# A change to a kernel

A Trainium2 kernel in Tile. Each change is traced through the code before it is run; then its result is given, and at the end why.

## The inputs

From the reference program:

~~~python
kernel_name = 'mk_decoder_preln_d1_seqx_r8_5eba38'
~~~

The reference program's inputs, by name, type and shape:

~~~text
x: float32 [2, 256, 512]
ctx_4096: float32 [2, 512, 512]
L0_attn_norm_w: float32 [512]
L0_attn_in_proj_w: float32 [18560, 512]
L0_attn_conv_w: float32 [10240, 4]
L0_attn_conv_b: float32 [10240]
L0_attn_dt_bias: float32 [128]
L0_attn_A_log: float32 [128]
L0_attn_Dp: float32 [128]
L0_attn_gnorm_w: float32 [8192]
L0_attn_out_proj_w: float32 [512, 8192]
L0_xattn_x1_scale: float32 [1]
L0_xattn_x1_zp: float32 [1]
L0_xattn_x2_scale: float32 [1]
L0_xattn_x2_zp: float32 [1]
L0_ffn_W: float32 [512, 512]
L0_ffn_b: float32 [512]
L0_ffn_A: float32 [512, 32]
L0_ffn_Bmat: float32 [32, 512]
L0_ffn_LiMEs: float32 [8, 32]
~~~

## The kernel

This version passes the check below. Parts that the changes do not touch are left out, as marked.

~~~python
from contextlib import ExitStack
import concourse.bass as bass
import concourse.tile as tile
from concourse import bass_isa, mybir
from concourse._compat import with_exitstack
F32 = mybir.dt.float32
AF = mybir.ActivationFunctionType
ALU = mybir.AluOpType
AX = mybir.AxisListType
PSUM = bass.MemoryType.PSUM
P = 128
NB = 2
NT = 4
T = NT * P
S = T // NB
D = 512
KD = D // P
NG = 8
GJ = 8
HD = 64
DI = NG * GJ * P
NE = 8
RANK = 32
NA = T // 2
NR = T + NB * P
WARMUP = 20
ROUND = 12582912.0
GATE0, HID0, B0, C0, DT0 = 0, 64, 128, 136, 144
def power(nc, pool, var, n, name):
    r0 = pool.tile([P, n], F32, tag="rs_r0", name=f"r0_{name}")
    ex = pool.tile([P, n], F32, tag="rs_ex", name=f"ex_{name}")
    nc.gpsimd.memset(ex[:], -0.5)
    nc.gpsimd.tensor_tensor(r0[:], var, ex[:], ALU.pow)
    return r0
def newton(nc, pool, out, r0, var, n, name):
    t0 = pool.tile([P, n], F32, tag="rs_t0", name=f"t0_{name}")
    nc.vector.tensor_tensor(t0[:], r0[:], r0[:], ALU.mult)
    nc.vector.tensor_tensor(t0[:], t0[:], var, ALU.mult)
    nc.vector.tensor_scalar(t0[:], t0[:], -0.5, 1.5, ALU.mult, ALU.add)
    nc.vector.tensor_tensor(out, r0[:], t0[:], ALU.mult)
# ... lines 41 to 66 left out
):
    nc = tc.nc
    manual = {mybir.EngineType.PE, mybir.EngineType.Pool, mybir.EngineType.DVE, mybir.EngineType.Activation}
    ctx.enter_context(tc.manual_schedule(engines=manual))
    const = ctx.enter_context(tc.tile_pool(name="const", bufs=1))
    wpool = ctx.enter_context(tc.tile_pool(name="weights", bufs=4))
    small = ctx.enter_context(tc.tile_pool(name="small", bufs=2))
    loaded = []
    def load_w(*rows, name):
        w = wpool.tile([P, 2, KD, P], F32, tag="w", name=name)
        if rows[1] == rows[0] + 1:
            ins = nc.sync.dma_start(out=w[:], in_=in_w[rows[0] : rows[0] + 2].rearrange("r p k o -> p r k o"))
        else:
            for n, r in enumerate(rows):
                ins = nc.sync.dma_start(out=w[:, n], in_=in_w[r])
        loaded.append(ins)
        return w
    acc = const.tile([P, NT, D], F32, name="acc")
# ... lines 85 to 87 left out
    ones = const.tile([P, P], F32, name="ones")
    ramp = const.tile([P, P], F32, name="ramp")
    ident = const.tile([P, P], F32, name="ident")
    nw = const.tile([P, KD], F32, name="nw")
    nc.sync.dma_start(out=nw[:], in_=norm_w)
    dtb = const.tile([P, 1], F32, name="dtb")
    alog = const.tile([P, 1], F32, name="alog")
    cw = const.tile([P, 80, 4], F32, name="cw")
    cb = const.tile([P, 80], F32, name="cb")
    gw = const.tile([P, NG * GJ], F32, name="gw")
    dsk = const.tile([P, NG * GJ], F32, name="dsk")
    sc = const.tile([P, 4], F32, name="sc")
    rsc = const.tile([P, 4], F32, name="rsc")
    hT = const.tile([P, KD, T], F32, name="hT")
    dt = const.tile([P, NT, P], F32, name="dt")
    dram = ctx.enter_context(tc.tile_pool(name="scratch", bufs=1, space=bass.MemoryType.DRAM))
    decays = dram.tile([P, NR], F32, name="decays")
    kvq = dram.tile([NB * 2, P, 2, D], F32, name="kvq")
    main = ctx.enter_context(ExitStack())
    ps_y = main.enter_context(tc.tile_pool(name="ps_y", bufs=1, space=PSUM))
    ps_misc = main.enter_context(tc.tile_pool(name="ps_misc", bufs=1, space=PSUM))
    ps_seed = main.enter_context(tc.tile_pool(name="ps_seed", bufs=1, space=PSUM))
    ps_out = main.enter_context(tc.tile_pool(name="ps_out", bufs=1, space=PSUM))
    pool = main.enter_context(tc.tile_pool(name="main", bufs=2))
    proj = ctx.enter_context(ExitStack())
    ps_proj = proj.enter_context(tc.tile_pool(name="ps_proj", bufs=2, space=PSUM))
    seed = ps_seed.tile([P, T], F32, tag="seed", name="seed")
    nc.vector.memset(ones[:], 1.0)
    nc.vector.tensor_tensor_scan(ramp[:], ones[:], ones[:], 0.0, ALU.mult, ALU.add)
    rowno = ps_misc.tile([P, P], F32, tag="misc", name="rowno")
    nc.tensor.matmul(rowno[:], ramp[0:1, :], ones[0:1, :], start=True, stop=True)
    nc.vector.tensor_tensor(ident[:], rowno[:], ramp[:], ALU.is_equal)
    warmup = ps_out.tile([P, P], F32, tag="po", name="warmup")
    for n in range(WARMUP):
        nc.tensor.matmul(warmup[:], ones[:], ones[:], start=True, stop=True)
    with ExitStack() as first:
        pro = first.enter_context(tc.tile_pool(name="pro", bufs=1))
        wdt = pool.tile([P, KD, P], F32, tag="conv", name="wdt")
        nc.sync.dma_start(out=wdt[:], in_=in_w[DT0])
        for to, of in ((dtb, dt_bias.rearrange("(h o) -> h o", o=1)), (alog, a_log.rearrange("(h o) -> h o", o=1))):
            nc.sync.dma_start(out=to[:], in_=of)
        mv = small.tile([P, NT, 2], F32, name="mv", bufs=1)
        for t in range(NT):
            st = pro.tile([P, 6], F32, tag="st", name=f"st_{t}", bufs=2)
            nc.vector.bn_stats(st[:], acc[:, t, :])
            nc.vector.bn_aggr(mv[:, t, :], st[:])
        both = pro.tile([P, NT], F32, name="both")
        nc.vector.tensor_scalar(both[:], mv[:, :, 1], 1.0 + 1e-5, 1e-10, ALU.mult, ALU.add)
        rboth = pro.tile([P, NT], F32, name="rboth")
        r0 = pro.tile([P, NT], F32, name="r0_both")
# ... lines 138 to 140 left out
        xh = [wpool.tile([P, 2, D], F32, tag="w", name=f"xh_{n}") for n in range(2)]
        pts = []
        for b in range(NB):
# ... lines 144 to 148 left out
            if b == 0:
                halves = [
                    ps.tile([P, 2, S], F32, tag=tag, name=f"pt_0_{tag}")[:]
                    for ps, tag in ((ps_misc, "misc"), (ps_y, "py"))
                ]
            else:
                halves = [
                    ps_proj.tile([P, 2, T], F32, tag="xy", name=f"pt_1_{h}")[:, 0, :].rearrange("p (k s) -> p k s", k=2)
# ... lines 157 to 164 left out
        pdt = ps_out.tile([P, T], F32, tag="po", name="pdt")
# ... lines 166 to 174 left out
        nega = pro.tile([P, 1], F32, name="nega")
        nc.scalar.activation(nega[:], alog[:], AF.Exp)
        nc.vector.tensor_scalar(nega[:], nega[:], -1.0, None, ALU.mult)
        soft0, soft1, soft2 = (
            wpool.tile([P, 4 * T], F32, tag="wo", name=f"soft_{n}", bufs=3) for n in range(3)
# ... lines 180 to 183 left out
        nc.scalar.activation(e, e, AF.Exp, scale=-1.0)
# ... lines 185 to 190 left out
        nc.scalar.activation(within, dth, AF.Exp, scale=nega[:])
        zeros = pro.tile([P, P], F32, name="zeros")
# ... lines 193 to 205 left out
    def dt_by_tokens():
        ptd = ps_y.tile([P, NT, P], F32, tag="py", name="ptd")
        for t in range(NT):
            nc.tensor.transpose(ptd[:, t, :], dth[:, t * P : (t + 1) * P], ident[:])
        nc.vector.tensor_copy(dt[:], ptd[:])
    res = {}
    def residual(n):
        if n == 0:
            res["var"] = small.tile([P, NT], F32, name="vare", bufs=1)
            nc.vector.tensor_scalar(res["var"][:], mv[:, :, 1], 1e-5, None, ALU.add)
            res["r0"] = power(nc, small, res["var"][:], NT, "l0")
        elif n == 1:
            res["rstd"] = small.tile([P, NT], F32, name="rstd_l0", bufs=1)
            newton(nc, small, res["rstd"][:], res["r0"], res["var"][:], NT, "l0")
        else:
            t = n - 2
            x1 = pool.tile([P, D], F32, tag="conv", name=f"x1_{t}")
            nc.vector.tensor_scalar(
                x1[:], acc[:, t, :], mv[:, t, 0:1], res["rstd"][:, t : t + 1], ALU.subtract, ALU.mult
            )
            nc.gpsimd.tensor_tensor(acc[:, t, :], acc[:, t, :], x1[:], ALU.add)
    def quantise(n):
        b, m = divmod(n, 2)
        w = wpool.tile([P, 2, D], F32, tag="w", name=f"kvin_{n}")
        nc.sync.dma_start(
            out=w[:], in_=ctx_kv[b, 2 * m * P : (2 * m + 2) * P].rearrange("(k p) n -> p k n", p=P)
        )
        yield
        nc.scalar.activation(w[:], w[:], AF.Relu, bias=sc[:, 3:4], scale=rsc[:, 2:3])
        yield
        nc.vector.tensor_scalar(w[:], w[:], 255.0, ROUND, ALU.min, ALU.add)
        nc.vector.tensor_scalar(w[:], w[:], ROUND, sc[:, 3:4], ALU.subtract, ALU.subtract)
        nc.sync.dma_start(out=kvq[n], in_=w[:])
        yield
# ... lines 240 to 243 left out
    hs = const.tile([P, 4, KD // 2, S], F32, name="hs")
    t1, t2, t3, t4 = (hs[:, n] for n in range(4))
    def sum_inputs():
        nc.gpsimd.tensor_tensor(t1, h00, h01, ALU.subtract)
        nc.gpsimd.tensor_tensor(t2, h11, t1, ALU.add)
        nc.gpsimd.tensor_tensor(t3, h11, h01, ALU.subtract)
        nc.gpsimd.tensor_tensor(t4, t2, h10, ALU.subtract)
    def project(pp, w):
        for k in range(KD):
            nc.tensor.matmul(pp, w[:, k, :], hT[:, k, :], start=(k == 0), stop=(k == KD - 1))
    def multiply(out, w, h):
        for k in range(KD // 2):
            nc.tensor.matmul(out, w[:, k, :], h[:, k, :], start=(k == 0), stop=(k == KD // 2 - 1))
    def by_batch(ap):
        return ap.rearrange("p (b s) -> p b s", b=NB)
    class Conv:
        def __init__(self, dst, pv, c, name):
            self.dst, self.pv, self.c = dst, pv, c
            self.a = pool.tile([P, T], F32, tag="conv", name=f"conv_{name}")
            nc.scalar.activation(
                by_batch(self.a[:]), pv, AF.Identity, bias=cb[:, c : c + 1], scale=cw[:, c, 3:4]
            )
        def taps(self):
            av, pv, c = by_batch(self.a[:]), self.pv, self.c
            for d in range(1, 4):
                nc.vector.scalar_tensor_tensor(
                    av[:, :, d:],
                    pv[:, :, : S - d],
                    cw[:, c, 3 - d : 4 - d],
                    av[:, :, d:],
                    ALU.mult,
                    ALU.add,
                )
        def finish(self):
            self.taps()
            nc.scalar.activation(self.dst, self.a[:], AF.Silu)
    class Tile:
        def __init__(self, c):
            self.c, self.plain = c, c <= GJ
            self.lT, self.mT = [], []
    def load_tile(c):
        z = Tile(c)
        z.w = wpool.tile([P, 2, KD, P], F32, tag="w", name=f"w_{c}")
        for n, r in enumerate((HID0 + c, GATE0 + c)):
            loaded.append(nc.sync.dma_start(out=z.w[:, n], in_=in_w[r]))
        z.dec = load_decays(c)
        return z
    def sum_weights(z):
        if not z.plain:
            a11, a12, a21, a22 = (z.w[:, r, h, :] for r in range(2) for h in (lo, hi))
            s = pool.tile([P, 3, KD // 2, P], F32, tag="ws", name=f"ws_{z.c}")
            s1, s2, s4 = (s[:, n] for n in range(3))
            s3 = a21
            nc.gpsimd.tensor_tensor(s1, a21, a22, ALU.add)
            nc.gpsimd.tensor_tensor(s2, s1, a11, ALU.add)
            nc.gpsimd.tensor_tensor(s3, a21, a11, ALU.add)
            nc.gpsimd.tensor_tensor(s4, s2, a12, ALU.add)
            z.a11, z.a12, z.a22, z.s1, z.s2, z.s3, z.s4 = a11, a12, a22, s1, s2, s3, s4
    def begin(z):
        z.xy = ps_proj.tile([P, 2, T], F32, tag="xy", name=f"xy_{z.c}")
        if z.plain:
            for n in range(2):
                project(z.xy[:, n, :], z.w[:, n])
            return
        z.halves = [z.xy[:, n, half] for n in range(2) for half in (slice(0, S), slice(S, T))]
        x0, x1, y0, y1 = z.halves
        multiply(x0, z.a11, h00)
        multiply(x1, z.s2, t2)
        multiply(y0, z.s1, t1)
        multiply(y1, z.s3, t3)
    def copy_first(z):
        if not z.plain:
            z.u = pool.tile([P, 2, S], F32, tag="u", name=f"u_{z.c}")
            nc.scalar.copy(z.u[:, 0], z.halves[0])
    def sum_begun(z):
        if not z.plain:
            z.v = pool.tile([P, 2, S], F32, tag="v", name=f"v_{z.c}", bufs=1)
            _, x1, _, y1 = z.halves
            u0, u1 = z.u[:, 0], z.u[:, 1]
            y = z.xy[:, 1, :].rearrange("p (n s) -> p n s", n=2)
            nc.vector.tensor_tensor(u1, x1, u0, ALU.subtract)
            nc.vector.tensor_tensor(z.v[:], y, z.u[:, 1:2].to_broadcast([P, 2, S]), ALU.subtract)
            nc.vector.tensor_tensor(u1, z.v[:, 0], y1, ALU.add)
    def complete(z):
        if not z.plain:
            _, x1, y0, y1 = z.halves
            multiply(x1, z.a12, h10)
            multiply(y0, z.s4, h11)
            multiply(y1, z.a22, t4)
    def sum_complete(z):
        if not z.plain:
            x1 = z.halves[1]
            y = z.xy[:, 1, :].rearrange("p (n s) -> p n s", n=2)
            nc.vector.tensor_tensor(x1, x1, z.u[:, 0], ALU.add)
            nc.vector.tensor_tensor(y, y, z.v[:], ALU.add)
    def start_conv(z):
        z.hid = pool.tile([P, T], F32, tag="hid", name=f"hid_{z.c}", bufs=2)
        flat = z.xy[:].rearrange("p n s -> p (n s)")
        z.conv = Conv(z.hid[:], by_batch(flat[:, 0:T] if z.plain else flat[:, S : S + T]), z.c, f"h_{z.c}")
    def gates(z, half):
        if half == 0:
            z.gate = pool.tile([P, T], F32, tag="gate", name=f"gate_{z.c}", bufs=2)
        cols = slice(half * S, (half + 1) * S)
        if not z.plain:
            nc.scalar.activation(z.gate[:, cols], (z.halves[3], z.u[:, 1])[half], AF.Silu, scale=-1.0)
        elif half == 0:
            nc.scalar.activation(z.gate[:], z.xy[:, 1, :], AF.Silu)
    def load_bc(g):
        return load_w(B0 + g, C0 + g, name=f"wbc_{g}")
    def project_state(g, n, wbc, pp):
        tag = ("bT", "cT")[n]
        project(pp, wbc[:, n])
        sT = pool.tile([P, T], F32, tag=tag, name=f"{tag}_{g}", bufs=1)
        return sT, Conv(sT[:], by_batch(pp), 64 + 8 * n + g, f"{tag}_{g}")
    def project_b(g, wbc):
        return project_state(g, 0, wbc, ps_out.tile([P, T], F32, tag="po", name=f"b_{g}")[:])
    def project_c(g, wbc):
        ps, tag = (ps_out, "po") if g == 1 else (ps_misc, "misc")
        return project_state(g, 1, wbc, ps.tile([P, T], F32, tag=tag, name=f"c_{g}")[:])
    def inside(g, bT, cT):
        pcb = ps_misc.tile([P, NT, P], F32, tag="misc", name=f"pcb_{g}")
        for t in range(NT):
            tok = slice(t * P, (t + 1) * P)
            nc.tensor.matmul(pcb[:, t, :], bT[:, tok], cT[:, tok], start=True, stop=True)
        inner = pool.tile([P, NT + NB, P], F32, tag="inner", name=f"inner_{g}")
        nc.scalar.copy(inner[:, 0:NT, :], pcb[:])
        return inner
    def between(g, bT, cT, inner, bank):
        ps, tag = bank
        pcr = ps.tile([P, NB, P], F32, tag=tag, name=f"pcr_{g}")
        for b in range(NB):
            tok0 = slice(b * S, b * S + P)
            tok1 = slice(b * S + P, (b + 1) * S)
            nc.tensor.matmul(pcr[:, b, :], bT[:, tok0], cT[:, tok1], start=True, stop=True)
        nc.scalar.copy(inner[:, NT : NT + NB, :], pcr[:])
    def load_decays(c):
        decs = []
        for n in range(2):
            dec = pool.tile([P, NR], F32, tag="dec", name=f"dec_{c}_{n}", bufs=5)
            loads.append(
                nc.sync.dma_start(out=dec[:], in_=decays[2 * c + n].partition_broadcast(P))
            )
            decs.append(dec)
        return decs
    def by_tokens(z):
        c = z.c
        pht = ps_misc.tile([P, NT, 2, HD], F32, tag="misc", name=f"pht_{c}")
        for t in range(NT):
            nc.tensor.transpose(
                pht[:, t].rearrange("p h d -> p (h d)"), z.hid[:, t * P : (t + 1) * P], ident[:]
            )
        z.hc = pool.tile([P, NT, 2, HD], F32, tag="hc", name=f"hc_{c}", bufs=2)
        nc.vector.tensor_tensor(
            z.hc[:],
            pht[:],
            dt[:, :, 2 * c : 2 * c + 2].unsqueeze(3).to_broadcast([P, NT, 2, HD]),
            ALU.mult,
        )
    def decayed(z, n):
        dec = z.dec[n]
        lT = pool.tile([P, NT + NB, P], F32, tag="lT", name=f"lT_{z.c}_{n}", bufs=4)
        nc.vector.tensor_tensor_scan(
            lT[:, 0:NT, :].rearrange("p t i -> p (t i)"), dec[:, 0:T], seed[:], 0.0, ALU.mult, ALU.add
        )
        for b in range(NB):
            nc.scalar.mul(lT[:, NT + b, :], dec[:, T + b * P : T + (b + 1) * P], lT[:, 2 * b, P - 1 : P])
        z.lT.append(lT)
    def weighted(z, n, inner):
        m = pool.tile([P, NT + NB, P], F32, tag="mT", name=f"mT_{z.c}_{n}", bufs=4)
        nc.gpsimd.tensor_tensor(m[:], z.lT[n][:], inner[:], ALU.mult)
        z.mT.append(m)
    def heads(z):
        z.py = ps_y.tile([P, T], F32, tag="py", name=f"py_{z.c}")
# ... lines 417 to 427 left out
    def gated(z, sqsum, yw):
        c, hid, gate, py = z.c, z.hid, z.gate, z.py
        y = pool.tile([P, T], F32, tag="y", name=f"y_{c}", bufs=1)
        nc.vector.scalar_tensor_tensor(
            py[:], hid[:], dsk[:, c : c + 1], py[:], ALU.mult, ALU.add
        )
        nc.vector.tensor_tensor(y[:], py[:], gate[:], ALU.mult)
        if c % GJ == 0:
            nc.scalar.activation(sqsum[:], y[:], AF.Square)
        else:
            sq = pool.tile([P, T], F32, tag="sq", name=f"sq_{c}", bufs=1)
            nc.scalar.activation(sq[:], y[:], AF.Square)
            nc.gpsimd.tensor_tensor(sqsum[:], sqsum[:], sq[:], ALU.add)
        nc.scalar.mul(yw, y[:], gw[:, c : c + 1])
    def norm(o):
        g = o.g
        pss = ps_misc.tile([P, NT], F32, tag="misc", name=f"pss_{g}")
        for t in range(NT):
            nc.tensor.matmul(
                pss[:, t : t + 1], o.sqsum[:, t * P : (t + 1) * P], ones[:, 0:1], start=True, stop=True
            )
        var = small.tile([P, NT], F32, tag="var", name=f"var_{g}")
        nc.vector.tensor_scalar(var[:], pss[:], 1.0 / (GJ * P), 1e-5, ALU.mult, ALU.add)
        def middle():
            o.r0 = power(nc, small, var[:], NT, f"g{g}")
        def end():
            o.rstd = small.tile([P, NT], F32, tag="rstd", name=f"rstd_{g}")
            newton(nc, small, o.rstd[:], o.r0, var[:], NT, f"g{g}")
        return middle, end
    class Out:
        def __init__(self, g):
            self.g, self.plain = g, g == NG - 1
            self.yw, self.wo, self.s1, self.t1, self.banks = [], [], [], [], []
    def new_yw(o):
        o.yw.append(pool.tile([P, 2, T], F32, tag="yw", name=f"yw_{o.g}_{len(o.yw)}", bufs=8))
    def left(o, r, h):
        return [w[:, h, r * S : (r + 1) * S] for w in o.yw]
    def right(o, h, n):
        cols = slice(n * (D // 2), (n + 1) * (D // 2))
        return [w[:, i, h, cols] for w in o.wo for i in range(2)]
    def load_wo(o):
        for m in range(2):
            w = wpool.tile([P, 2, 2, D], F32, tag="wo", name=f"wo_{o.g}_{m}", bufs=3)
            r0 = (o.g * GJ + 4 * m) * P
            nc.sync.dma_start(
                out=w[:], in_=out_w[r0 : r0 + 4 * P].rearrange("(i h p) o -> p i h o", p=P, h=2)
            )
            o.wo.append(w)
    def sum_s1s3(o, k):
        w = o.yw[k]
        s1 = pool.tile([P, S], F32, tag="s1", name=f"s1_{o.g}_{k}", bufs=5)
        nc.gpsimd.tensor_tensor(s1[:], w[:, 0, S:T], w[:, 1, S:T], ALU.add)
        nc.gpsimd.tensor_tensor(w[:, 0, S:T], w[:, 0, 0:S], w[:, 0, S:T], ALU.subtract)
        o.s1.append(s1[:])
    def sum_s2(o, k):
        w = o.yw[k]
        nc.gpsimd.tensor_tensor(w[:, 0, 0:S], o.s1[k], w[:, 0, 0:S], ALU.subtract)
    def sum_s4(o, k):
        w = o.yw[k]
        nc.gpsimd.tensor_tensor(w[:, 1, 0:S], w[:, 1, 0:S], w[:, 0, 0:S], ALU.subtract)
    def sum_t1(o, m):
        w = o.wo[m]
        t1 = pool.tile([P, 2, S], F32, tag="t1", name=f"t1_{o.g}_{m}")
        nc.gpsimd.tensor_tensor(t1[:], w[:, :, 0, S:D], w[:, :, 0, 0:S], ALU.subtract)
        o.t1.append(t1)
    def sum_t2(o, m):
        w = o.wo[m]
        nc.gpsimd.tensor_tensor(w[:, :, 0, 0:S], w[:, :, 1, S:D], o.t1[m][:], ALU.subtract)
    def sum_t3(o, m):
        w = o.wo[m]
        nc.gpsimd.tensor_tensor(w[:, :, 0, S:D], w[:, :, 1, S:D], w[:, :, 0, S:D], ALU.subtract)
    def sum_t4(o, m):
        w = o.wo[m]
        nc.gpsimd.tensor_tensor(w[:, :, 1, 0:S], w[:, :, 0, 0:S], w[:, :, 1, 0:S], ALU.subtract)
    usual_sums = {
        4 - GJ: [(sum_s1s3, 0)],
        6 - GJ: [(sum_s1s3, 1)],
        0: [(sum_s1s3, 2)],
        2: [(sum_s1s3, 3), (sum_t1, 0), (sum_t1, 1)],
        3: [(sum_s2, 0), (sum_s2, 1), (sum_s2, 2), (sum_s2, 3), (sum_t2, 0), (sum_t2, 1)],
        4: [(sum_t3, 0), (sum_t3, 1)],
# ... lines 509 to 511 left out
    turns_of_sums = [usual_sums] * (NG - 1)
    def block(o, lhs, rhs, name):
        o.po = ps_out.tile([P, 2, S], F32, tag="po", name=f"{name}_{o.g}")
        for t in range(2):
            for k in range(GJ // 2):
                nc.tensor.matmul(
                    o.po[:, t, :], lhs[k][:, t * P : (t + 1) * P], rhs[k], start=(k == 0), stop=(k == GJ // 2 - 1)
                )
    def add_block(o, r, n):
        cols = slice(n * (D // 2), (n + 1) * (D // 2))
        for t in range(2):
            tt = 2 * r + t
            nc.vector.scalar_tensor_tensor(
                acc[:, tt, cols], o.po[:, t, :], o.rstd[:, tt : tt + 1], acc[:, tt, cols], ALU.mult, ALU.add
            )
    def seventh(o, m):
        sub, add = ALU.subtract, ALU.add
        early = o.g == NG - 2
        if m == 0:
            block(o, left(o, 0, 0), right(o, 0, 0), "m1")
            o.u = pool.tile([P, 2, S], F32, tag="ou", name=f"ou_{o.g}", bufs=1)
            nc.scalar.copy(o.u[:], o.po[:])
        elif m == 1:
            block(o, left(o, 0, 1), right(o, 1, 0), "m2")
            middle, end = norm(o)
            nc.vector.tensor_tensor(o.po[:], o.po[:], o.u[:], add)
            middle()
            return lambda: (end(), add_block(o, 0, 0))
        elif m == 2:
            block(o, left(o, 0, 0), right(o, 0, 0), "m6")
            nc.vector.tensor_tensor(o.u[:], o.po[:], o.u[:], add)
            if early:
                nc.vector.tensor_tensor(o.u4[:], o.u4[:], o.u[:], add)
        elif m == 3:
            block(o, o.s1, [t[:, i] for t in o.t1 for i in range(2)], "m5")
            o.u4 = pool.tile([P, 2, S], F32, tag="ou4", name=f"ou4_{o.g}", bufs=1)
            if early:
                nc.scalar.copy(o.u4[:], o.po[:])
            else:
                nc.vector.tensor_tensor(o.u4[:], o.po[:], o.u[:], add)
        elif m == 4:
            block(o, left(o, 1, 0), right(o, 0, 1), "m7")
            nc.vector.tensor_tensor(o.u[:], o.po[:], o.u[:], add)
            nc.vector.tensor_tensor(o.po[:], o.po[:], o.u4[:], add)
            add_block(o, 1, 1)
        elif m == 5:
            block(o, left(o, 0, 1), right(o, 1, 1), "m3")
            nc.vector.tensor_tensor(o.po[:], o.po[:], o.u4[:], add)
            add_block(o, 0, 1)
        else:
            block(o, left(o, 1, 1), right(o, 1, 0), "m4")
            nc.vector.tensor_tensor(o.po[:], o.u[:], o.po[:], sub)
            add_block(o, 1, 0)
        return lambda: None
    def project_out(o, t, tiles):
        for j in tiles:
            nc.tensor.matmul(
                o.banks[t],
                o.yw[j // 2][:, j % 2, t * P : (t + 1) * P],
                o.wo[j // 4][:, j // 2 % 2, j % 2, :],
                start=(j == 0),
                stop=(j == GJ - 1),
            )
    def add_out(o, t):
        nc.vector.scalar_tensor_tensor(
            acc[:, t, :], o.banks[t], o.rstd[:, t : t + 1], acc[:, t, :], ALU.mult, ALU.add
        )
    last = main.enter_context(tc.tile_pool(name="last", bufs=1))
    fa = last.tile([P, KD, RANK], F32, name="fa")
    lim = last.tile([NE, RANK], F32, name="lim")
    limT = last.tile([RANK, NE], F32, name="limT")
    fb8 = last.tile([P, NE], F32, name="fb8")
    s12 = last.tile([P, 1], F32, name="s12")
    mzp = last.tile([P, 1], F32, name="mzp")
    mhalf = last.tile([P, 1], F32, name="mhalf")
    warm = last.tile([P, 1], F32, name="warm")
    kv, ends = [], {}
    def load_small():
        for n, to in enumerate((gw,)):
            nc.sync.dma_start(out=to[:], in_=gnorm_w)
        for half in range(2):
            nc.sync.dma_start(
                out=dsk[half * HD : (half + 1) * HD, :], in_=d_skip[half].partition_broadcast(HD)
            )
        for n, a in enumerate((x1_scale, x1_zp, x2_scale, x2_zp)):
            nc.sync.dma_start(out=sc[:, n : n + 1], in_=a.partition_broadcast(P))
        nc.sync.dma_start(out=fa[:], in_=ffn_a.rearrange("(k p) r -> p k r", p=P))
        nc.sync.dma_start(out=lim[:], in_=limes)
        nc.sync.dma_start(out=limT[:], in_=limes_t)
        nc.sync.dma_start(out=fb8[:], in_=ffn_b[0:NE].partition_broadcast(P))
    def scales():
        nc.vector.reciprocal(rsc[:, 0:1], sc[:, 0:1])
        nc.vector.reciprocal(rsc[:, 2:3], sc[:, 2:3])
        nc.vector.tensor_tensor(s12[:], sc[:, 0:1], sc[:, 2:3], ALU.mult)
        nc.gpsimd.memset(mhalf[:], -0.5)
    def load_last():
        fbm = pool.tile([P, D], F32, tag="cT", name="fbm", bufs=1)
        ends["fbm"] = fbm
        nc.sync.dma_start(out=fbm[0:RANK, :], in_=ffn_bm)
        nc.sync.dma_start(out=fbm[RANK : RANK + 1, :], in_=ffn_b.rearrange("(o d) -> o d", o=1))
        for n in range(2 * NB):
            w = wpool.tile([P, 2, D], F32, tag="w", name=f"kv_{n}")
            nc.sync.dma_start(out=w[:], in_=kvq[n])
            kv.append(w)
        ends["wf"] = wpool.tile([P, KD, D], F32, tag="wo", name="wf", bufs=3)
        nc.sync.dma_start(out=ends["wf"][:], in_=ffn_w.rearrange("(k p) o -> p k o", p=P))
    class Rows:
        def __init__(self, t):
            self.t, self.acc = t, acc[:, t, :]
        def stats(self, name):
            t = self.t
            st = small.tile([P, 6], F32, tag="t_st", name=f"st_{name}_{t}")
            nc.vector.bn_stats(st[:], self.acc)
            self.mv = small.tile([P, 2], F32, tag="t_mv", name=f"mv_{name}_{t}", bufs=4)
            nc.vector.bn_aggr(self.mv[:], st[:])
            self.var = small.tile([P, 1], F32, tag="t_var", name=f"var_{name}_{t}", bufs=4)
            nc.vector.tensor_scalar(self.var[:], self.mv[:, 1:2], 1e-5, None, ALU.add)
            self.r0 = small.tile([P, 1], F32, tag="t_r0", name=f"r0_{name}_{t}", bufs=4)
            nc.gpsimd.tensor_tensor(self.r0[:], self.var[:], mhalf[:], ALU.pow)
        def scaled(self, name, scale):
            t = self.t
            t0 = small.tile([P, 1], F32, tag="t_t0", name=f"t0_{name}_{t}")
            nc.vector.scalar_tensor_tensor(t0[:], self.r0[:], self.r0[:], self.var[:], ALU.mult, ALU.mult)
            nc.vector.tensor_scalar(t0[:], t0[:], -0.5, 1.5, ALU.mult, ALU.add)
            r = small.tile([P, 1], F32, tag="t_r", name=f"r_{name}_{t}")
            if scale is None:
                nc.vector.tensor_tensor(r[:], self.r0[:], t0[:], ALU.mult)
            else:
                nc.vector.scalar_tensor_tensor(r[:], self.r0[:], t0[:], scale, ALU.mult, ALU.mult)
            self.x = pool.tile([P, D], F32, tag="hid", name=f"x_{name}_{t}", bufs=2)
            nc.vector.tensor_scalar(self.x[:], self.acc, self.mv[:, 0:1], r[:], ALU.subtract, ALU.mult)
        def quantise(self):
            x = self.x
            nc.scalar.activation(x[:], x[:], AF.Relu, bias=sc[:, 1:2])
            nc.vector.tensor_scalar(x[:], x[:], 255.0, ROUND, ALU.min, ALU.add)
            nc.vector.tensor_scalar(x[:], x[:], ROUND, sc[:, 1:2], ALU.subtract, ALU.subtract)
        def transpose(self, name, tag, bufs):
            ps, bank = ((ps_misc, "misc"), (ps_y, "py"))[self.t % 2]
            self.pt = ps.tile([P, KD, P], F32, tag=bank, name=f"pt_{name}_{self.t}")
            for k in range(KD):
                nc.tensor.transpose(self.pt[:, k, :], self.x[:, k * P : (k + 1) * P], ident[:])
            self.xT = pool.tile([P, KD, P], F32, tag=tag, name=f"xT_{name}_{self.t}", bufs=bufs)
            nc.scalar.copy(self.xT[:], self.pt[:])
        def product(self, bank, of, stop=True, ks=range(KD)):
            for k in ks:
                nc.tensor.matmul(bank, self.xT[:, k, :], of(k), start=(k == 0), stop=(stop and k == KD - 1))
    rows = [Rows(t) for t in range(NT)]
    def bank(name):
        return ends["ps"].tile([P, T], F32, tag="bank", name=name)[:]
    def context(t):
        rows[t].pq = bank(f"pq_{t}")
        rows[t].product(rows[t].pq, lambda k: kv[2 * (t // 2) + k // 2][:, k % 2, :])
    def add_context(t):
        nc.vector.scalar_tensor_tensor(acc[:, t, :], rows[t].pq, s12[:], acc[:, t, :], ALU.mult, ALU.add)
    sel = last.tile([P, 2, NB, NE], F32, name="sel")
    def odd(ap):
        return ap.rearrange("p (a two) -> p a two", two=2)[:, :, 1]
    def begin_select():
        ends["pa"] = ps_seed.tile([P, 2, NB, NE], F32, tag="seed", name="pa")
        ends["zT"] = pool.tile([P, T], F32, tag="sqsum", name="zT", bufs=1)
        ends["zp"] = pool.tile([P, T], F32, tag="bT", name="zp", bufs=1)
        nc.gpsimd.memset(ends["zp"][RANK : RANK + 1, :], 1.0)
    def select(t):
        xT, pa, zT, wf = rows[t].xT, ends["pa"], ends["zT"], ends["wf"]
        pz = ps_out.tile([RANK, P], F32, tag="po", name=f"pz_{t}")
# ... lines 677 to 681 left out
        part = slice(half * HD, (half + 1) * HD)
# ... lines 683 to 686 left out
    def select_delta(t):
        b, half = divmod(t, 2)
        part = slice(half * HD, (half + 1) * HD)
        tok = slice(t * P, (t + 1) * P)
        nc.tensor.matmul(
            ends["pa"][part, 1, b, :], odd(ends["zT"][0:RANK, tok]), limT[:], start=True, stop=True
        )
    def feed_forward(t, ks=range(KD)):
        if ks[0] == 0:
            rows[t].pf = bank(f"pf_{t}")
        rows[t].product(rows[t].pf, lambda k: ends["wf"][:, k, :], stop=False, ks=ks)
    def weights_of_experts():
# ... lines 699 to 703 left out
        mx = last.tile([P, 2], F32, name="mx")
        nc.vector.tensor_reduce(mx[:], sel[:], AX.XY, ALU.max, apply_absolute_value=True)
        mall = last.tile([P, 2], F32, name="mall")
# ... lines 707 to 709 left out
        lo = last.tile([P, NB, NE], F32, name="lo")
        nc.vector.tensor_scalar(lo[:], sel[:, 0], mall[:, 0:1], None, ALU.mult)
        nc.vector.scalar_tensor_tensor(lo[:], sel[:, 1], mall[:, 1:2], lo[:], ALU.mult, ALU.add)
        def each(ap):
            return ap.unsqueeze(2).to_broadcast([P, NB, NE])
        red = last.tile([P, NB], F32, name="red")
# ... lines 716 to 721 left out
        top = last.tile([P, NB, NE], F32, name="top")
        for b in range(NB):
            nc.vector.max(top[:, b, :], lo[:, b, :])
        mk = last.tile([P, NB, NE], F32, name="mk")
# ... lines 726 to 735 left out
    def experts(lo):
        zT, zp, fbm = (ends[n] for n in ("zT", "zp", "fbm"))
        pwT = ps_misc.tile([NE, NA], F32, tag="misc", name="pwT")
# ... lines 739 to 741 left out
        wT = last.tile([NE, NA], F32, name="wT")
        nc.vector.tensor_copy(wT[:], pwT[:])
        pmx = ps_y.tile([RANK, NA], F32, tag="py", name="pmx")
# ... lines 745 to 757 left out
        for t in range(NT):
            pf = rows[t].pf
            out_t = pool.tile([P, D], F32, tag="lT", name=f"out_{t}", bufs=4)
            nc.vector.tensor_tensor(out_t[:], acc[:, t, :], pf, ALU.add)
            nc.sync.dma_start(out=out[t * P : (t + 1) * P, :], in_=out_t[:])
    outs = [Out(g) for g in range(NG)]
    ends_of = []
    def finish(z):
        g, j = divmod(z.c, GJ)
        o = outs[g]
        heads(z)
        if j == 0:
            o.sqsum = pool.tile([P, T], F32, tag="sqsum", name=f"sqsum_{g}", bufs=1)
        if j % 2 == 0:
            new_yw(o)
        gated(z, o.sqsum, o.yw[-1][:, j % 2, :])
    usual = {1: 0, 2: 1, 4: 2, 5: 3, 6: 4, 7: 5, 8: 6}
    turns = [usual] * (NG - 2) + [{1: 0, 2: 1, 3: 3, 4: 2, 5: 4, 6: 5, 7: 6}]
    inner = {}
    NTILE = NG * GJ
    last_o = outs[NG - 1]
    sum_inputs()
    tiles = [load_tile(0)]
    wbc = load_bc(0)
    nc.sync.dma_start(out=cw[:], in_=conv_w)
    nc.sync.dma_start(out=cb[:], in_=conv_b)
    load_small()
    states, convs = {}, {}
    for c in range(NTILE + 2):
        g, j = divmod(c, GJ)
        z = tiles[c] if c < NTILE else None
        z1 = tiles[c - 1] if 1 <= c <= NTILE else None
        z2 = tiles[c - 2] if c >= 2 else None
        if z:
            begin(z)
        if c + 1 < NTILE:
            tiles.append(load_tile(c + 1))
            sum_weights(tiles[c + 1])
        if z1:
            sum_complete(z1)
        while ends_of:
            ends_of.pop()()
        q, part = divmod(c - 7, GJ)
        if 0 <= q < 2 * NB and part <= 2:
            if part == 0:
                part_of_context = quantise(q)
            next(part_of_context)
        if z1:
            start_conv(z1)
            gates(z1, 0)
        if z:
            copy_first(z)
        if c > 1 and z1:
            decayed(z1, 0)
            weighted(z1, 0, inner[z1.c // GJ])
        if c == 1:
            convs.pop(1).finish()
        if z1:
            gates(z1, 1)
            z1.conv.finish()
        if z:
            sum_begun(z)
        if 1 in convs:
            convs.pop(1).finish()
        for o, turn in ((outs[g] if z else None, j - GJ), (outs[g - 1], j)):
            if o and 0 <= o.g <= g and not o.plain:
                for stage, n in turns_of_sums[o.g].get(turn, ()):
                    stage(o, n)
        if c > 1 and z1:
            decayed(z1, 1)
            weighted(z1, 1, inner[z1.c // GJ])
        if c == 1:
            inner[0] = inside(0, states[0], states[1])
            between(0, states[0], states[1], inner[0], (ps_y, "py"))
            nc.vector.tensor_copy(seed[:].rearrange("p (t i) -> p t i", t=NT), ident[:].unsqueeze(1).to_broadcast([P, NT, P]))
            for n in range(2):
                decayed(z1, n)
            for n in range(2):
                weighted(z1, n, inner[0])
        if z and j == 6 and g + 1 < NG:
            inner[g + 1] = inside(g + 1, states[0], states[1])
        if z and j == 7 and g + 1 < NG:
            between(g + 1, states[0], states[1], inner[g + 1], (ps_misc, "misc"))
        if c == NTILE or (0 < g < NG and j == 1):
            with tc.issue_after(loads[7].ins):
                load_wo(outs[g - 1])
        for o, turn in ((outs[g - 1], j), (outs[g - 2], j + GJ)):
            if 0 <= o.g < g and not o.plain and turn in turns[o.g]:
                ends_of.append(seventh(o, turns[o.g][turn]))
        if c >= NTILE:
            if c == NTILE:
                proj.close()
                ends["ps"] = main.enter_context(tc.tile_pool(name="ps_tail", bufs=4, space=PSUM))
            if c == NTILE:
                last_o.banks.append(ps_out.tile([P, T], F32, tag="po", name="po_0")[:])
                project_out(last_o, 0, range(6))
            else:
                last_o.banks += [bank(f"po_{t}") for t in range(1, NT)]
                project_out(last_o, 1, range(6))
                project_out(last_o, 2, range(2))
        if c == 0:
            states[0], conv_b = project_b(0, wbc)
            dt_by_tokens()
        if z2:
            finish(z2)
        if z and j == 3 and g + 1 < NG:
            states[0], conv_b = project_b(g + 1, wbc)
        if z1:
            by_tokens(z1)
        if c == 0 or (z and j == 3 and g + 1 < NG):
            conv_b.finish()
        if z:
            complete(z)
        if 2 <= c < GJ:
            residual(c - 2)
        if c == 1:
            scales()
        if z and j == 1 and g + 1 < NG:
            wbc = load_bc(g + 1)
        if c == NTILE - 1:
            load_last()
        if c == 0 or c == 4 or (z and j == 3 and 0 < g < NG - 1):
            states[1], convs[1] = project_c(g + 1 if c else 0, wbc)
    project_out(last_o, 0, range(6, 7))
    project_out(last_o, 2, range(2, 6))
    middle, end = norm(last_o)
    middle()
# ... lines 885 to 946 left out
def kernel(**inputs):
# ... lines 948 to 982 left out
    for name, v in operands:
        v = np.ascontiguousarray(v)
        arrays[f"in_{name}"] = v
        args.append(
            nc.dram_tensor(f"in_{name}", v.shape, mybir.dt.from_np(v.dtype), kind="ExternalInput").ap()
        )
    args.append(nc.dram_tensor("out_0", (T, D), F32, kind="ExternalOutput").ap())
# ... lines 990 to 994 left out
~~~

## The check

Each version is built for the chip and then run in the instruction-level simulator with its race detector on. The run must end, and the outputs must be finite and agree with the reference within bounds. A version can fail by a data race, a semaphore race, a deadlock, NaN or inf, wrong values, a read of memory that it has not written, or a refusal by the build. The simulator fills memory that was never written with NaN and refuses most reads of bytes that still belong to an earlier tile. Tile gives a tile its slot at its first write; tiles of one tag take their slots in the order in which the code first writes them, while other ready work may be reordered; a deadlock over slots is found when the kernel is built. The race detector takes semaphore waits and drains, with what follows from them, as order. Queue order serves between TensorE's matmuls and transposes, except in the row-tile case below; on another engine it does not order a compute instruction's write after an earlier compute instruction's read, whatever the distance. It also counts as data races, when nothing orders them, two engines on one PSUM bank and 32-partition quadrant, reads included; two matmuls from different row tiles of one tiling mode into one bank and quadrant; and two Pool instructions in which different Q7 cores both read or both write the same 16 partitions, the cores being counted from each operand's start partition. A wait on an engine's compute instruction covers its earlier compute instructions. Most reads of SBUF or PSUM bytes last written under another tensor's name are refused, padding included.

## Change 1, to the kernel above

~~~diff
--- before.py
+++ after.py
@@ -71,16 +71,6 @@
     const = ctx.enter_context(tc.tile_pool(name="const", bufs=1))
     wpool = ctx.enter_context(tc.tile_pool(name="weights", bufs=4))
     small = ctx.enter_context(tc.tile_pool(name="small", bufs=2))
-    loaded = []
-    def load_w(*rows, name):
-        w = wpool.tile([P, 2, KD, P], F32, tag="w", name=name)
-        if rows[1] == rows[0] + 1:
-            ins = nc.sync.dma_start(out=w[:], in_=in_w[rows[0] : rows[0] + 2].rearrange("r p k o -> p r k o"))
-        else:
-            for n, r in enumerate(rows):
-                ins = nc.sync.dma_start(out=w[:, n], in_=in_w[r])
-        loaded.append(ins)
-        return w
     acc = const.tile([P, NT, D], F32, name="acc")
     nc.scalar.preload_act_table_set("natural_log_exp_and_others")
     for t in range(NT):
@@ -94,6 +84,7 @@
     alog = const.tile([P, 1], F32, name="alog")
     cw = const.tile([P, 80, 4], F32, name="cw")
     cb = const.tile([P, 80], F32, name="cb")
+    ncw = const.tile([P, NG, 4], F32, name="ncw")
     gw = const.tile([P, NG * GJ], F32, name="gw")
     dsk = const.tile([P, NG * GJ], F32, name="dsk")
     sc = const.tile([P, 4], F32, name="sc")
@@ -257,41 +248,39 @@
     def by_batch(ap):
         return ap.rearrange("p (b s) -> p b s", b=NB)
     class Conv:
-        def __init__(self, dst, pv, c, name):
-            self.dst, self.pv, self.c = dst, pv, c
+        def __init__(self, dst, pvs, w, c, name):
+            self.dst, self.w = dst, w
             self.a = pool.tile([P, T], F32, tag="conv", name=f"conv_{name}")
-            nc.scalar.activation(
-                by_batch(self.a[:]), pv, AF.Identity, bias=cb[:, c : c + 1], scale=cw[:, c, 3:4]
-            )
-        def taps(self):
-            av, pv, c = by_batch(self.a[:]), self.pv, self.c
+            av, n = by_batch(self.a[:]), NB // len(pvs)
+            self.parts = [(av[:, i * n : (i + 1) * n], pv) for i, pv in enumerate(pvs)]
+            for a, pv in self.parts:
+                nc.scalar.activation(a, pv, AF.Identity, bias=cb[:, c : c + 1], scale=w[:, 3:4])
+        def finish(self):
             for d in range(1, 4):
-                nc.vector.scalar_tensor_tensor(
-                    av[:, :, d:],
-                    pv[:, :, : S - d],
-                    cw[:, c, 3 - d : 4 - d],
-                    av[:, :, d:],
-                    ALU.mult,
-                    ALU.add,
-                )
-        def finish(self):
-            self.taps()
+                for a, pv in self.parts:
+                    nc.vector.scalar_tensor_tensor(
+                        a[:, :, d:], pv[:, :, : S - d], self.w[:, 3 - d : 4 - d], a[:, :, d:], ALU.mult, ALU.add
+                    )
             nc.scalar.activation(self.dst, self.a[:], AF.Silu)
     class Tile:
         def __init__(self, c):
-            self.c, self.plain = c, c <= GJ
+            self.c, self.name, self.plain = c, f"{c}", c <= GJ
+            self.rows = HID0 + c, GATE0 + c
             self.lT, self.mT = [], []
-    def load_tile(c):
-        z = Tile(c)
-        z.w = wpool.tile([P, 2, KD, P], F32, tag="w", name=f"w_{c}")
-        for n, r in enumerate((HID0 + c, GATE0 + c)):
-            loaded.append(nc.sync.dma_start(out=z.w[:, n], in_=in_w[r]))
-        z.dec = load_decays(c)
-        return z
+    class State:
+        def __init__(self, g):
+            self.g, self.name, self.plain = g, f"bc_{g}", g <= 1
+            self.rows = B0 + g, C0 + g
+    def load(z):
+        z.w = wpool.tile([P, 2, KD, P], F32, tag="w", name=f"w_{z.name}")
+        for n, r in enumerate(z.rows):
+            nc.sync.dma_start(out=z.w[:, n], in_=in_w[r])
+        if isinstance(z, Tile):
+            z.dec = load_decays(z.c)
     def sum_weights(z):
         if not z.plain:
             a11, a12, a21, a22 = (z.w[:, r, h, :] for r in range(2) for h in (lo, hi))
-            s = pool.tile([P, 3, KD // 2, P], F32, tag="ws", name=f"ws_{z.c}")
+            s = pool.tile([P, 3, KD // 2, P], F32, tag="ws", name=f"ws_{z.name}")
             s1, s2, s4 = (s[:, n] for n in range(3))
             s3 = a21
             nc.gpsimd.tensor_tensor(s1, a21, a22, ALU.add)
@@ -300,7 +289,7 @@
             nc.gpsimd.tensor_tensor(s4, s2, a12, ALU.add)
             z.a11, z.a12, z.a22, z.s1, z.s2, z.s3, z.s4 = a11, a12, a22, s1, s2, s3, s4
     def begin(z):
-        z.xy = ps_proj.tile([P, 2, T], F32, tag="xy", name=f"xy_{z.c}")
+        z.xy = ps_proj.tile([P, 2, T], F32, tag="xy", name=f"xy_{z.name}")
         if z.plain:
             for n in range(2):
                 project(z.xy[:, n, :], z.w[:, n])
@@ -313,11 +302,11 @@
         multiply(y1, z.s3, t3)
     def copy_first(z):
         if not z.plain:
-            z.u = pool.tile([P, 2, S], F32, tag="u", name=f"u_{z.c}")
+            z.u = pool.tile([P, 2, S], F32, tag="u", name=f"u_{z.name}")
             nc.scalar.copy(z.u[:, 0], z.halves[0])
     def sum_begun(z):
         if not z.plain:
-            z.v = pool.tile([P, 2, S], F32, tag="v", name=f"v_{z.c}", bufs=1)
+            z.v = pool.tile([P, 2, S], F32, tag="v", name=f"v_{z.name}", bufs=1)
             _, x1, _, y1 = z.halves
             u0, u1 = z.u[:, 0], z.u[:, 1]
             y = z.xy[:, 1, :].rearrange("p (n s) -> p n s", n=2)
@@ -336,10 +325,21 @@
             y = z.xy[:, 1, :].rearrange("p (n s) -> p n s", n=2)
             nc.vector.tensor_tensor(x1, x1, z.u[:, 0], ALU.add)
             nc.vector.tensor_tensor(y, y, z.v[:], ALU.add)
+    def hid_of(z):
+        return by_batch(z.xy[:].rearrange("p n s -> p (n s)")[:, 0:T] if z.plain else z.xy[:].rearrange("p n s -> p (n s)")[:, S : S + T])
     def start_conv(z):
-        z.hid = pool.tile([P, T], F32, tag="hid", name=f"hid_{z.c}", bufs=2)
-        flat = z.xy[:].rearrange("p n s -> p (n s)")
-        z.conv = Conv(z.hid[:], by_batch(flat[:, 0:T] if z.plain else flat[:, S : S + T]), z.c, f"h_{z.c}")
+        if isinstance(z, Tile):
+            z.hid = pool.tile([P, T], F32, tag="hid", name=f"hid_{z.c}", bufs=2)
+            z.convs = [Conv(z.hid[:], [hid_of(z)], cw[:, z.c], z.c, f"h_{z.c}")]
+            return
+        g = z.g
+        z.sT = [pool.tile([P, T], F32, tag=f"{n}T", name=f"{n}T_{g}", bufs=1) for n in "bc"]
+        z.convs = [Conv(z.sT[0][:], [hid_of(z)], cw[:, 64 + g], 64 + g, f"b_{g}")]
+        if z.plain:
+            pvs, w = [by_batch(z.xy[:, 1, :])], cw[:, 72 + g]
+        else:
+            pvs, w = [a.unsqueeze(1) for a in (z.halves[3], z.u[:, 1])], ncw[:, g]
+        z.convs.append(Conv(z.sT[1][:], pvs, w, 72 + g, f"c_{g}"))
     def gates(z, half):
         if half == 0:
             z.gate = pool.tile([P, T], F32, tag="gate", name=f"gate_{z.c}", bufs=2)
@@ -348,18 +348,6 @@
             nc.scalar.activation(z.gate[:, cols], (z.halves[3], z.u[:, 1])[half], AF.Silu, scale=-1.0)
         elif half == 0:
             nc.scalar.activation(z.gate[:], z.xy[:, 1, :], AF.Silu)
-    def load_bc(g):
-        return load_w(B0 + g, C0 + g, name=f"wbc_{g}")
-    def project_state(g, n, wbc, pp):
-        tag = ("bT", "cT")[n]
-        project(pp, wbc[:, n])
-        sT = pool.tile([P, T], F32, tag=tag, name=f"{tag}_{g}", bufs=1)
-        return sT, Conv(sT[:], by_batch(pp), 64 + 8 * n + g, f"{tag}_{g}")
-    def project_b(g, wbc):
-        return project_state(g, 0, wbc, ps_out.tile([P, T], F32, tag="po", name=f"b_{g}")[:])
-    def project_c(g, wbc):
-        ps, tag = (ps_out, "po") if g == 1 else (ps_misc, "misc")
-        return project_state(g, 1, wbc, ps.tile([P, T], F32, tag=tag, name=f"c_{g}")[:])
     def inside(g, bT, cT):
         pcb = ps_misc.tile([P, NT, P], F32, tag="misc", name=f"pcb_{g}")
         for t in range(NT):
@@ -500,8 +488,8 @@
         w = o.wo[m]
         nc.gpsimd.tensor_tensor(w[:, :, 1, 0:S], w[:, :, 0, 0:S], w[:, :, 1, 0:S], ALU.subtract)
     usual_sums = {
-        4 - GJ: [(sum_s1s3, 0)],
-        6 - GJ: [(sum_s1s3, 1)],
+        -4: [(sum_s1s3, 0)],
+        -2: [(sum_s1s3, 1)],
         0: [(sum_s1s3, 2)],
         2: [(sum_s1s3, 3), (sum_t1, 0), (sum_t1, 1)],
         3: [(sum_s2, 0), (sum_s2, 1), (sum_s2, 2), (sum_s2, 3), (sum_t2, 0), (sum_t2, 1)],
@@ -509,7 +497,8 @@
         5: [(sum_s4, 0), (sum_s4, 1), (sum_s4, 2), (sum_s4, 3)],
         6: [(sum_t4, 0), (sum_t4, 1)],
     }
-    turns_of_sums = [usual_sums] * (NG - 1)
+    last_sums = {n + (n >= 4): of for n, of in usual_sums.items()}
+    turns_of_sums = [usual_sums] * (NG - 2) + [last_sums]
     def block(o, lhs, rhs, name):
         o.po = ps_out.tile([P, 2, S], F32, tag="po", name=f"{name}_{o.g}")
         for t in range(2):
@@ -600,6 +589,7 @@
         nc.sync.dma_start(out=limT[:], in_=limes_t)
         nc.sync.dma_start(out=fb8[:], in_=ffn_b[0:NE].partition_broadcast(P))
     def scales():
+        nc.vector.tensor_scalar(ncw[:], cw[:, 72:80], -1.0, None, ALU.mult)
         nc.vector.reciprocal(rsc[:, 0:1], sc[:, 0:1])
         nc.vector.reciprocal(rsc[:, 2:3], sc[:, 2:3])
         nc.vector.tensor_tensor(s12[:], sc[:, 0:1], sc[:, 2:3], ALU.mult)
@@ -771,113 +761,118 @@
         if j % 2 == 0:
             new_yw(o)
         gated(z, o.sqsum, o.yw[-1][:, j % 2, :])
+    GT = GJ + 1
+    BC = GJ // 2
+    order = []
+    for g in range(NG):
+        for q in range(GT):
+            if q != BC:
+                order.append((g, q, Tile(g * GJ + q - (q > BC))))
+            elif g + 1 < NG:
+                order.append((g, q, State(g + 1)))
+    order += [(NG, q, None) for q in range(2)]
     usual = {1: 0, 2: 1, 4: 2, 5: 3, 6: 4, 7: 5, 8: 6}
-    turns = [usual] * (NG - 2) + [{1: 0, 2: 1, 3: 3, 4: 2, 5: 4, 6: 5, 7: 6}]
+    turns = [usual] * (NG - 2) + [{1: 0, 2: 1, 3: 3, 5: 2, 6: 4, 7: 5, 8: 6}]
     inner = {}
-    NTILE = NG * GJ
     last_o = outs[NG - 1]
     sum_inputs()
-    tiles = [load_tile(0)]
-    wbc = load_bc(0)
+    load(order[0][2])
+    state = State(0)
+    load(state)
     nc.sync.dma_start(out=cw[:], in_=conv_w)
     nc.sync.dma_start(out=cb[:], in_=conv_b)
     load_small()
-    states, convs = {}, {}
-    for c in range(NTILE + 2):
-        g, j = divmod(c, GJ)
-        z = tiles[c] if c < NTILE else None
-        z1 = tiles[c - 1] if 1 <= c <= NTILE else None
-        z2 = tiles[c - 2] if c >= 2 else None
+    for s, (g, q, z) in enumerate(order):
+        z1, z2 = (order[s - n][2] if s >= n else None for n in (1, 2))
+        tile1 = isinstance(z1, Tile)
+        c = g * GJ + q - (q > BC) if q != BC or g == NG else None
         if z:
             begin(z)
-        if c + 1 < NTILE:
-            tiles.append(load_tile(c + 1))
-            sum_weights(tiles[c + 1])
+        if order[min(s + 1, len(order) - 1)][2]:
+            load(order[s + 1][2])
+            sum_weights(order[s + 1][2])
         if z1:
             sum_complete(z1)
         while ends_of:
             ends_of.pop()()
-        q, part = divmod(c - 7, GJ)
-        if 0 <= q < 2 * NB and part <= 2:
+        n, part = divmod(s - GJ, GT)
+        if 0 <= n < 2 * NB and part <= 2:
             if part == 0:
-                part_of_context = quantise(q)
+                part_of_context = quantise(n)
             next(part_of_context)
+        if s == 1:
+            for conv in state.convs:
+                conv.finish()
         if z1:
             start_conv(z1)
+        if tile1:
             gates(z1, 0)
         if z:
             copy_first(z)
-        if c > 1 and z1:
+        if tile1 and s > 1:
             decayed(z1, 0)
             weighted(z1, 0, inner[z1.c // GJ])
-        if c == 1:
-            convs.pop(1).finish()
         if z1:
-            gates(z1, 1)
-            z1.conv.finish()
+            if tile1:
+                gates(z1, 1)
+            for conv in z1.convs:
+                conv.finish()
+            if not tile1:
+                state = z1
         if z:
             sum_begun(z)
-        if 1 in convs:
-            convs.pop(1).finish()
-        for o, turn in ((outs[g] if z else None, j - GJ), (outs[g - 1], j)):
+        for o, turn in ((outs[g] if g < NG else None, q - GT), (outs[g - 1], q)):
             if o and 0 <= o.g <= g and not o.plain:
                 for stage, n in turns_of_sums[o.g].get(turn, ()):
                     stage(o, n)
-        if c > 1 and z1:
+        if tile1 and s > 1:
             decayed(z1, 1)
             weighted(z1, 1, inner[z1.c // GJ])
-        if c == 1:
-            inner[0] = inside(0, states[0], states[1])
-            between(0, states[0], states[1], inner[0], (ps_y, "py"))
-            nc.vector.tensor_copy(seed[:].rearrange("p (t i) -> p t i", t=NT), ident[:].unsqueeze(1).to_broadcast([P, NT, P]))
+        if s == 1:
+            inner[0] = inside(0, *state.sT)
+            between(0, *state.sT, inner[0], (ps_y, "py"))
+            nc.vector.tensor_copy(
+                seed[:].rearrange("p (t i) -> p t i", t=NT), ident[:].unsqueeze(1).to_broadcast([P, NT, P])
+            )
             for n in range(2):
                 decayed(z1, n)
             for n in range(2):
                 weighted(z1, n, inner[0])
-        if z and j == 6 and g + 1 < NG:
-            inner[g + 1] = inside(g + 1, states[0], states[1])
-        if z and j == 7 and g + 1 < NG:
-            between(g + 1, states[0], states[1], inner[g + 1], (ps_misc, "misc"))
-        if c == NTILE or (0 < g < NG and j == 1):
+        if q == GT - 2 and g + 1 < NG:
+            inner[g + 1] = inside(g + 1, *state.sT)
+        if q == GT - 1 and g + 1 < NG:
+            between(g + 1, *state.sT, inner[g + 1], (ps_misc, "misc"))
+        if g == NG and q == 0 or 0 < g < NG and q == 1:
             with tc.issue_after(loads[7].ins):
                 load_wo(outs[g - 1])
-        for o, turn in ((outs[g - 1], j), (outs[g - 2], j + GJ)):
-            if 0 <= o.g < g and not o.plain and turn in turns[o.g]:
-                ends_of.append(seventh(o, turns[o.g][turn]))
-        if c >= NTILE:
-            if c == NTILE:
-                proj.close()
-                ends["ps"] = main.enter_context(tc.tile_pool(name="ps_tail", bufs=4, space=PSUM))
-            if c == NTILE:
-                last_o.banks.append(ps_out.tile([P, T], F32, tag="po", name="po_0")[:])
-                project_out(last_o, 0, range(6))
-            else:
-                last_o.banks += [bank(f"po_{t}") for t in range(1, NT)]
-                project_out(last_o, 1, range(6))
-                project_out(last_o, 2, range(2))
-        if c == 0:
-            states[0], conv_b = project_b(0, wbc)
+        o = outs[g - 1]
+        if 0 <= o.g < g and not o.plain and q in turns[o.g]:
+            ends_of.append(seventh(o, turns[o.g][q]))
+        if g == NG and q == 0:
+            proj.close()
+            ends["ps"] = main.enter_context(tc.tile_pool(name="ps_tail", bufs=4, space=PSUM))
+            last_o.banks.append(ps_out.tile([P, T], F32, tag="po", name="po_0")[:])
+            project_out(last_o, 0, range(6))
+        elif g == NG:
+            last_o.banks += [bank(f"po_{t}") for t in range(1, NT)]
+            project_out(last_o, 1, range(6))
+            project_out(last_o, 2, range(2))
+        if s == 0:
+            begin(state)
             dt_by_tokens()
-        if z2:
+            start_conv(state)
+        if isinstance(z2, Tile):
             finish(z2)
-        if z and j == 3 and g + 1 < NG:
-            states[0], conv_b = project_b(g + 1, wbc)
-        if z1:
+        if tile1:
             by_tokens(z1)
-        if c == 0 or (z and j == 3 and g + 1 < NG):
-            conv_b.finish()
         if z:
             complete(z)
-        if 2 <= c < GJ:
-            residual(c - 2)
-        if c == 1:
+        if 2 <= s < 2 + 2 + NT:
+            residual(s - 2)
+        if s == 1:
             scales()
-        if z and j == 1 and g + 1 < NG:
-            wbc = load_bc(g + 1)
-        if c == NTILE - 1:
+        if isinstance(z, Tile) and z.c == NG * GJ - 1:
             load_last()
-        if c == 0 or c == 4 or (z and j == 3 and 0 < g < NG - 1):
-            states[1], convs[1] = project_c(g + 1 if c else 0, wbc)
     project_out(last_o, 0, range(6, 7))
     project_out(last_o, 2, range(2, 6))
     middle, end = norm(last_o)
~~~

### Trace

1. The diff, hunk by hunk.
 - `loaded` and `load_w` go.
 - `ncw`, [P, 8, 4], joins `const` (128 bytes per partition).
 - `Conv` takes a list `pvs` and a weight slice `w`.
 - `State` and `load` replace `load_tile`, using tag `w`.
 - `ws`, `xy`, `u` and `v` tiles are renamed by `z.name`.
 - `hid_of` and `start_conv` also serve States, with tags `conv`, `bT`, `cT`.
 - `load_bc`, `project_state`, `project_b` and `project_c` go, leaving `po` and `misc`.
 - `last_sums` shifts the sums of group 6.
 - `scales` writes `ncw`.
 - The loop runs over `order`: nine turns a group, a State at q=4, eight turns in group 7, then two empty turns.

2. Indices of `order`. For g=0..6 the nine entries are tiles 8g..8g+3, State(g+1), tiles 8g+4..8g+7: q=5 gives 8g+5-1. For g=7, q=4 is not appended, so q runs 0..3, 5..8 and ends on tile 63. Then come (8,0,None) and (8,1,None). `order[min(s + 1, len(order) - 1)][2]` is None on both last turns, so no load runs off the list. `outs[g] if g < NG else None` guards outs[8]. `outs[g - 1]` at g=0 is outs[7], refused by `0 <= o.g < g`. Indices hold.

3. PSUM slots of `xy`, two slots of two banks. Writers in order: `pt_1_0`, `pt_1_1`, `xy_0`, `xy_bc_0`, `xy_1`, `xy_2`. The new point is s=1: `begin(z)` for tile 1 must take the slot of `xy_bc_0`, whose last readers (the taps of `state.convs`) stand later in the same turn. Can PE wait on ACT and DVE while those wait on PE? ACT and DVE first run `for conv in state.convs: conv.finish()`, fed by `begin(state)` in turn 0, ahead of tile 1 on PE. Then come the Identity and taps of tile 0, fed by `begin` of turn 0. `decayed` is skipped by `s > 1`, and `copy_first` and `sum_begun` do nothing for a plain tile. `inside(0, ...)` comes after. No reader of `xy_0` or `xy_bc_0` needs a matmul behind tile 1, so there is a stall but no cycle. At s=2, `xy_2` takes the slot of `xy_0`, read for the last time in turn 1. From there each slot is reused two turns later, after its readers of the turn between.

4. Slots of `conv`, two. Turn 0 writes `conv_b_0` and `conv_c_0` after `wdt` has fed `pdt`. Turn 1 finishes both before `start_conv(z1)` asks for `conv_h_0`. At s=5, State(1) opens two Convs before finishing either; the slots hold `conv_h_3`, finished at s=4, and `x1_0`, read by `nc.gpsimd.tensor_tensor(acc[:, t, :], ...)` at the end of s=4. Pool reaches that add without anything from turn 5, so both slots free. In a middle group, q=5 finds only earlier tiles' finished Convs.

5. Does C come out with the right sign and batch order? With raw weights, `s1=a21+a22`, `s2=s1+a11`, `s3=a21+a11`, `s4=s2+a12` is Winograd's scheme with the second row negated. The existing use agrees: `(z.halves[3], z.u[:, 1])[half]` with `scale=-1.0`, half 0 being batch 0. The State uses `pvs = [halves[3], u[:, 1]]` in that order, and `n = NB // 2 = 1` gives `av[:, 0:1]` and `av[:, 1:2]`. `ncw` is minus `cw[:, 72:80]`, so ncw times minus C equals cw times C; the bias `cb[:, 72+g]` is not negated and should not be. B reads `flat[:, S:S+T]`, that is x1 and y0, as `hid` does. The values match.

6. Are those bytes final when read? `u1` is last written by `sum_begun` in the State's own turn. `halves[3]` is last written by `sum_complete(z1)`, called before `start_conv(z1)`. `u` has two slots: at q=5 `copy_first(z)` takes the other one, and the State's `u` is wanted again only two turns on. `v` (one slot) is read in `sum_complete` before the next `sum_begun`. `ncw` is written at s=1, in turn with `cw` loaded; its first reader is State(2), at s=9+5=14.

7. Operands. ACT reads [P,1,S] from PSUM or SBUF, writes SBUF and takes [P,1] scalars. DVE's `scalar_tensor_tensor` has one PSUM or SBUF input and `a` in SBUF, all starting at partition 0. The Trainium skill's VectorE page on two instructions with no wait makes different start quadrants of two SBUF inputs the hang condition; both start in quadrant 0 here. The PSUM page allows one PSUM tensor input, and there is never a second. `cw[:, c][:, 3:4]` is a slice of a slice, as `w[:, n]` already was in `project`. Legal.

8. `bT` and `cT`, one slot each. State(g+1) writes them at q=5 of g; `inside` reads at q=7 and `between` at q=8; the next write is five or more turns later. State(0) is read at s=1, and State(1) writes at s=5. `state = z1` happens at q=5, so turns 7 and 8 of g see State(g+1). `inner[g+1]` is ready for q=1 of the next group. `inner` has two slots; the one overwritten at q=7 held inner[g-1], last used by `weighted` at q=0. Later `fbm` takes `cT` and `zp` takes `bT`, after `between(7)` at g=6, q=8. No stale tile.

9. Tag `w`, four slots: at s the live ones are w_s, w_{s+1} and a `kvin` for three turns from s=8, 17, 26 or 35. The load that comes round to `kvin`'s slot follows its DMA to `kvq`. `dec` has five: at s=1 `dec_2_1` waits on `decayed(z1, 0)`, which needs only earlier decays and `seed`. Only a DMA waits, and the work that frees the slot does not need that DMA, so this closes.

10. Output sums, usual groups. yw[0] holds tiles finished at q=2,3, summed at q=5. yw[1]: finished q=4,5, summed q=7. yw[2]: finished q=7,8, summed at next q=0. yw[3]: finished next q=0,1, summed q=2. m1's block at q=1 uses `left(o, 0, 0)`, even tiles only; tile 6 was finished at q=0. `sqsum` is complete at q=1, and `norm` at q=2 precedes the new allocation in `finish`. S2 and T2 are made at q=3 for m6 at q=4; S4 at 5 and T4 at 6 for m3 at 7 and m4 at 8. `s1` has five slots: at q=5 one new plus four old, then m5 frees the old.

11. Group 6 in g=7: sums at 2, 3, 5, 6, 7; turns 1, 2, 3, 5, 6, 7, 8 carry m 0, 1, 3, 2, 4, 5, 6. S2 and T2 (q=3) precede m=2 (q=5); T3 is made at q=5 before m=4; S4 at 6 before m=5; T4 at 7 before m=6. No key falls on the missing q=4. m=3 before m=2 suits `early`. `po` is drained by `ends_of` before each next block.

12. Tail. At (8,0), z1 is tile 63; its Conv and gates precede `proj.close()`. Tiles 0..5 of group 7 are finished by q=8, so `range(6)` is ready. `load_last` sits at tile 63 as before. `residual` still covers s=2..7.

13. Names. `loaded` and `load_w` have no remaining printed use. Lines left out (among them experts, heads, kernel, select, weights_of_experts, and the unprinted tail) could use them; nothing printed shows that. The SBUF growth is small.

14. Weighing: every suspicion closed. The riskiest new access is `begin` of tile 1 into the slot of `xy_bc_0` at s=1; `if s == 1: for conv in state.convs: conv.finish()`, placed before `start_conv(z1)`, lets it drain. Next is the fp32 rounding of the Winograd form now applied to B and C ahead of expert selection, of the kind the tiles already carry. The forecast is that the version passes.

Verdict before the run: it passes the check (chance of passing: 83 in 100).

### Result

The version passed the check.

## Why change 1 passed

A near version deadlocked:

~~~text
DeadlockException: Deadlock detected!
Tile dec_2_1_323 (needed by I-324, InstDMACopy from kernel.py::372) is waiting for a slot of tag 'dec' of pool 'main' (bufs=5); all of that tag's slots are held by dec_0_0_252, dec_0_1_254, dec_1_0_284, dec_1_1_286, dec_2_0_321.
Tile conv_h_0_326 (needed by I-327, InstActivation from kernel.py::257) is waiting for a slot of tag 'conv' of pool 'main' (bufs=2); all of that tag's slots are held by conv_b_0_305, conv_c_0_307.
Tile w_5_579 (needed by I-580, InstDMACopy from kernel.py::277) is waiting for a slot of tag 'w' of pool 'weights' (bufs=4); all of that tag's slots are held by w_2_318, w_3_387, w_4_515, w_bc_1_453.
[cut]
~~~

From that version to this one:

~~~diff
--- before.py
+++ after.py
@@ -801,4 +801,7 @@
                 part_of_context = quantise(n)
             next(part_of_context)
+        if s == 1:
+            for conv in state.convs:
+                conv.finish()
         if z1:
             start_conv(z1)
@@ -810,7 +813,4 @@
             decayed(z1, 0)
             weighted(z1, 0, inner[z1.c // GJ])
-        if s == 1:
-            for conv in state.convs:
-                conv.finish()
         if z1:
             if tile1:
~~~

The change could most easily have broken on the two slots of tag `conv`. In turn s=0 `start_conv(state)` opens `conv_b_0` and `conv_c_0` together, and they hold both slots until `finish()` has run their taps and Silu. In turn s=1 `start_conv(z1)` asks for a third tile, `conv_h_0`. What keeps it right is the loop `for conv in state.convs:` with `conv.finish()`, under `if s == 1:` and ahead of `start_conv(z1)`.

The near version runs that loop after `start_conv(z1)`. ACT and DVE are in `tc.manual_schedule(engines=manual)`, so the Identity activation that first writes `conv_h_0` stands on ACT before the Silus that would free a slot. It waits for instructions behind itself. The message says so: `conv_h_0_326` waits while `conv_b_0_305` and `conv_c_0_307` hold the tag.

Its other two lines are likely consequences. `dec_2_1_323` needs the scan of tile 0, which stands behind that tile's taps on DVE; the loads of `w_5_579` wait on work further behind.

The deciding rule is that a slot is taken at the first write, in code order within a tag, and freed only after the holder's last use. The check's description states the first part; the code's order and the message supply the rest.

On a chip. No chip run of this version is shown, and a pass in the simulator leaves that open.

The trace in hindsight. The forecast was right. Step 4 decided it: "Turn 1 finishes both before `start_conv(z1)` asks for `conv_h_0`". Step 14 ranked the slot of `xy_bc_0` above it, yet named the same protecting lines.

Step 9 is false twice. "which needs only earlier decays and `seed`": on the manual DVE queue the scan also stands behind the taps of `conv_h_0`, and the near version stalled with `dec_2_1_323` waiting. "at s the live ones are w_s, w_{s+1} and a `kvin`": at s=0 `w_bc_0` is live as well, three of four.

Step 11 is false in "sums at 2, 3, 5, 6, 7": `last_sums` also has key 0, so in g=7 the turns are 0, 2, 3, 5, 6, 7. Its "`po` is drained by `ends_of`" holds only for m=1; for every other m the last reader of `o.po` stands in `seventh` itself, and the function it returns does nothing.

The pass settles step 14's doubt about rounding and step 13's about unprinted uses of removed names.

To carry over. When a change opens two tiles of a two-slot tag in one turn and finishes them in the next, check that on a manually scheduled engine the instructions that release a slot do not stand behind the first write of the tag's next tile.
